# A change to a kernel

A Trainium2 kernel in Tile for eight cores. Each change is traced through the code before it is run; then its result is given, and at the end why.

## The inputs

From the reference program:

~~~python
kernel_name = 'mk_seq_preln_d1_jaxref_r8_80a1b8'
~~~

The reference program's inputs, by name, type and shape, before any split over the cores:

~~~text
L0_attn_x: bfloat16 [8, 512, 128]
L0_attn_Wq: bfloat16 [128, 128]
L0_attn_bq: bfloat16 [128]
L0_attn_Wk: bfloat16 [128, 128]
L0_attn_bk: bfloat16 [128]
L0_attn_Wv: bfloat16 [128, 128]
L0_attn_bv: bfloat16 [128]
L0_attn_Wo: bfloat16 [128, 128]
L0_attn_bo: bfloat16 [128]
L0_ffn_Wr: bfloat16 [8, 128]
L0_ffn_br: bfloat16 [8]
L0_ffn_W1: bfloat16 [8, 512, 128]
L0_ffn_b1: bfloat16 [8, 512]
L0_ffn_W2: bfloat16 [8, 128, 512]
L0_ffn_b2: bfloat16 [8, 128]
L0_ffn_gamma: bfloat16 [128]
L0_ffn_beta: bfloat16 [128]
~~~

## The kernel

This version passes the check below.

~~~python
import contextlib
import ml_dtypes
import numpy as np
import concourse.bass as bass
import concourse.tile as tile
from concourse import mybir
F32 = mybir.dt.float32
BF = mybir.dt.bfloat16
I32 = mybir.dt.int32
U32 = mybir.dt.uint32
ALU = mybir.AluOpType
AF = mybir.ActivationFunctionType
AX = mybir.AxisListType
ET = mybir.EngineType
PSUM = bass.MemoryType.PSUM
SCALE = float(1.0 / np.sqrt(8.0))
EPS = 1e-5
SAFE = 60.0
UNSCALED = (8,8,8,4)
def input_shard_spec():
    m = ("core_a", "core_b", "hbm")
    return {
        "L0_attn_x": (m, None, None),
        "L0_ffn_W1": (m, None, None),
        "L0_ffn_W2": (m, None, None),
        "L0_ffn_b1": (m, None),
    }
class Plan:
    CAPS = {"s": 3, "o": 3, "v": 2, "y": 2, "x": 8}
    QUEUES = ("PE", "ACT", "DVE", "POOL")
    def __init__(self, slots):
        self.slots, self.tasks, self.held = slots, [], {}
    def add(self, eng, dur, fn, deps=(), prio=0, cat=None, nb=1, slot=None):
        engs = (eng,) if isinstance(eng, str) else eng
        durs = (dur,) if isinstance(dur, (int, float)) else dur
        t = dict(engs=engs, durs=durs, fn=fn, deps=list(deps), prio=prio, cat=cat, nb=nb, slot=slot, users=[], fin=None, eng=None, n=len(self.tasks))
        self.tasks.append(t)
        return t
    @staticmethod
    def lat(a, b):
        if a == b:
            return 0 if a == "PE" else 130
        return 200 if a == "PE" else 180 if b == "PE" else 140
    def released(self, holder, k=0):
        if holder is None:
            return 0
        users = holder["users"][k:k + 1] if holder["cat"] == "s" else holder["users"]
        if holder["fin"] is None or any(u["fin"] is None for u in users):
            return None
        return max([holder["fin"]] + [u["fin"] + 180 for u in users])
    def run(self):
        free = dict.fromkeys(self.QUEUES, 0)
        slots = {c: [] for c in self.slots}
        banks = [(self.held.get(i), 0) for i in range(8)]
        todo = list(self.tasks)
        while todo:
            best = None
            for t in todo:
                if any(d["fin"] is None for d in t["deps"]):
                    continue
                at, pick = 0, []
                if t["slot"]:
                    h = slots[t["slot"]]
                    if len(h) >= self.slots[t["slot"]]:
                        at = self.released(h[-self.slots[t["slot"]]])
                        if at is None:
                            continue
                if t["cat"]:
                    known = sorted((r, i) for i, r in enumerate(self.released(*b) for b in banks) if r is not None)
                    if len(known) < t["nb"]:
                        continue
                    pick = [i for _, i in known[:t["nb"]]]
                    at = max(at, known[t["nb"] - 1][0])
                    mine = [self.released(*b) for b in banks if b[0] and b[0]["cat"] == t["cat"]]
                    cap = self.CAPS[t["cat"]]
                    if t["cat"] == "s" and t["prio"] < -3 + 30 * 0.001:
                        cap = 5
                    if t["cat"] == "o":
                        nxt = next((o for o in todo if o["cat"] == "s"), None)
                        cap = 6 if nxt is None else 3
                    over = len(mine) + t["nb"] - cap
                    if over > 0:
                        rel = sorted(r for r in mine if r is not None)
                        if len(rel) < over:
                            continue
                        at = max(at, rel[over - 1])
                opt = None
                for e, d in zip(t["engs"], t["durs"]):
                    es = self.QUEUES if e == "ALL" else () if e == "NET" else (e,)
                    b = max([at] + [free[x] for x in es] + [w["fin"] + self.lat(w["eng"], e) for w in t["deps"]])
                    if opt is None or b + d < opt[1]:
                        opt = (b, b + d, e, es)
                key = (opt[0], t["prio"], t["n"])
                if best is None or key < best[0]:
                    best = (key, t, opt, pick)
            assert best is not None, [t["n"] for t in todo]
            _, t, (b, f, e, es), pick = best
            t["start"], t["fin"], t["eng"], t["banks"] = b, f, e, pick
            for x in es:
                free[x] = f
            for k, i in enumerate(pick):
                banks[i] = (t, k)
            if t["slot"]:
                slots[t["slot"]].append(t)
            todo.remove(t)
        for t in sorted(self.tasks, key=lambda t: (t["start"], t["n"])):
            t["fn"](t)
def kernel(tc, ins, outs):
    nc = tc.nc
    out = outs[0]
    I = {k[3:]: v for k, v in ins.items()}
    x = I["attn_x"]
    V, G, A, T = nc.vector, nc.gpsimd, nc.scalar, nc.tensor
    tab = np.zeros((128, 280), np.float32)
    tab[:, 0:128] = np.eye(128)
    for p in range(128):
        tab[p, 128 + 8 * (p // 8):128 + 8 * (p // 8) + 8] = 1.0
        tab[p, 256 + p // 8] = 1.0
        tab[p, 272:280] = np.arange(8)
    tab_d = nc.inline_tensor(tab, name="tabd")
    idb_d = nc.inline_tensor(np.eye(128).astype(ml_dtypes.bfloat16), name="idbd")
    with contextlib.ExitStack() as st:
        cp = st.enter_context(tc.tile_pool(name="const", bufs=1))
        wk = st.enter_context(tc.tile_pool(name="work", bufs=4))
        wk3 = st.enter_context(tc.tile_pool(name="work3", bufs=4))
        wp = st.enter_context(tc.tile_pool(name="wprob", bufs=8))
        bank = st.enter_context(tc.tile_pool(name="bank", bufs=1, space=PSUM))
        B = [bank.tile([128, 512], F32, name=f"bank{i}") for i in range(8)]
        def view(i, shape=(128, 512), dt=F32):
            n = int(np.prod(shape[1:]))
            ap = B[i][:].bitcast(BF)[:, 0:n] if dt == BF else B[i][:, 0:n]
            return ap.rearrange("p (a b) -> p a b", b=shape[2]) if len(shape) == 3 else ap
        x_sb = cp.tile([128, 4, 128], BF, name="x_sb")
        nc.sync.dma_start(out=x_sb[:, 0:2, :], in_=x[0, 0:256, :].rearrange("(p c) d -> p c d", p=128))
        nc.scalar.dma_start(out=x_sb[:, 2:4, :], in_=x[0, 256:512, :].rearrange("(c p) d -> p c d", p=128))
        identb = cp.tile([128, 128], BF, name="identb")
        nc.sync.dma_start(out=identb[:], in_=idb_d[:, :])
        wsm = cp.tile([128, 4, 128], BF, name="wsm")
        nc.sync.dma_start(out=wsm[:, 1, :], in_=I["attn_Wk"][:, :])
        nc.scalar.dma_start(out=wsm[:, 0, :], in_=I["attn_Wq"][:, :])
        A.preload_act_table_set("natural_log_exp_and_others")
        bqk = cp.tile([128, 2], BF, name="bqk")
        nc.gpsimd.dma_start(out=bqk[:, 1:2], in_=I["attn_bk"][:].rearrange("(p o) -> p o", o=1))
        nc.gpsimd.dma_start(out=bqk[:, 0:1], in_=I["attn_bq"][:].rearrange("(p o) -> p o", o=1))
        nc.sync.dma_start(out=wsm[:, 2, :], in_=I["attn_Wv"][:, :])
        cst = cp.tile([128, 280], F32, name="cst")
        nc.sync.dma_start(out=cst[:], in_=tab_d[:, :])
        W1s = cp.tile([128, 4, 128], BF, name="W1s")
        nc.sync.dma_start(out=W1s[:], in_=I["ffn_W1"][0].rearrange("(fi p) d -> p fi d", p=128))
        W2s = cp.tile([128, 512], BF, name="W2s")
        nc.sync.dma_start(out=W2s[:], in_=I["ffn_W2"][0])
        def bcast(name, ap, n):
            t = cp.tile([128, n], BF, name=name)
            nc.sync.dma_start(out=t[:], in_=ap.partition_broadcast(128))
            return t
        bvB = bcast("bvB", I["attn_bv"][:], 128)
        b1r = cp.tile([4, 128], BF, name="b1r")
        nc.sync.dma_start(out=b1r[:], in_=I["ffn_b1"][0].rearrange("(fi p) -> fi p", p=128))
        nc.sync.dma_start(out=wsm[:, 3, :], in_=I["attn_Wo"][:, :])
        wr = cp.tile([8, 128], BF, name="wr")
        nc.sync.dma_start(out=wr[:], in_=I["ffn_Wr"][:, :])
        br = cp.tile([8, 1], BF, name="br")
        nc.sync.dma_start(out=br[:], in_=I["ffn_br"][:].rearrange("(p o) -> p o", o=1))
        boB = bcast("boB", I["attn_bo"][:], 128)
        b2p = cp.tile([128, 128], BF, name="b2p")
        G.memset(b2p[:], 0.0)
        nc.sync.dma_start(out=b2p[0:8, :], in_=I["ffn_b2"][:, :])
        gammaB = bcast("gammaB", I["ffn_gamma"][:], 128)
        betaB = bcast("betaB", I["ffn_beta"][:], 128)
        identf = cst[:, 0:128]
        hmask = cst[:, 256:272]
        iota8 = cst[:, 272:280]
        warm = cp.tile([128, 512], BF, name="warm")
        V.memset(warm[:], 0.0)
        epst = cp.tile([128, 1], F32, name="epst")
        G.memset(epst[:], EPS)
        onesb = cp.tile([128, 128], BF, name="onesb")
        G.memset(onesb[:], 1.0)
        Va = cp.tile([128, 4, 16, 9], BF, name="Va")
        G.memset(Va[:], 1.0)
        mhalf = cp.tile([128, 1], F32, name="mhalf")
        G.memset(mhalf[:], -0.5)
        econst = cp.tile([128, 1], F32, name="econst")
        G.memset(econst[:], float(np.e))
        xas, rbps = [], []
        for i in range(4):
            t = cp.tile([128, 128], F32, name=f"xa{i}")
            G.memset(t[:, 127:128], 1.0)
            xas.append(t)
            t = cp.tile([128, 128], BF, name=f"rbp{i}")
            G.memset(t[:], 0.0)
            rbps.append(t)
        aslow = cp.tile([128, 4, 16, 8], BF, name="aslow")
        G.memset(aslow[:], 0.0)
        Kzs = [cp.tile([128, 512], BF, name=f"Kz{h}") for h in range(16)]
        ybufs = [cp.tile([128, 128], BF, name=f"yb{c}") for c in range(4)]
        everys = [cp.tile([64, 8, 256] if c > 1 else [128, 8, 128], BF, name=f"every{c}") for c in range(4)]
        wown = [cp.tile([128, 512], BF, name=f"wown{i}") for i in range(2)]
        W1T = cp.tile([128, 8, 512], BF, name="W1T")
        W2T = cp.tile([128, 8, 512], BF, name="W2T")
        cc = st.enter_context(tc.collective(replica_groups=[list(range(8))], shared_outs=[W1T[:], W2T[:]] + [e[:] for e in everys], sems=6))
        def share(i, dst, src, pairs=False):
            if pairs:
                cc.remote_dma_broadcast_einops(dst, src, remote_sem=cc.sems[i], repeat="R (p t) f -> S p R (t f)", sizes={"t": 2})
            else:
                cc.remote_dma_broadcast_einops(dst, src, remote_sem=cc.sems[i], repeat="R p f -> S p R f")
            cc.wait_inc(cc.sems[i], 16, acquire=[dst])
        st1 = cp.tile([128, 4, 6], F32, name="st1")
        mv1 = cp.tile([128, 4, 2], F32, name="mv1")
        rs1 = cp.tile([128, 4], F32, name="rs1")
        xn = cp.tile([128, 4, 128], BF, name="xn")
        bqkf = cp.tile([128, 2], F32, name="bqkf")
        G.tensor_copy(out=bqkf[:], in_=bqk[:])
        WT = cp.tile([128, 4, 128], BF, name="WT")
        xnT = cp.tile([128, 512], BF, name="xnT")
        KT = cp.tile([128, 512], BF, name="KT")
        QT = cp.tile([128, 512], BF, name="QT")
        with tc.manual_schedule(engines={ET.PE, ET.DVE, ET.Activation}):
            pd = view(7)
            for _ in range(7):
                T.matmul(pd, lhsT=warm[:, 0:128], rhs=warm[:], start=True, stop=True)
            for a in range(2):
                cs = slice(2 * a, 2 * a + 2)
                for c in (2 * a, 2 * a + 1):
                    V.bn_stats(out=st1[:, c, :], in_=x_sb[:, c, :])
                for c in (2 * a, 2 * a + 1):
                    V.bn_aggr(out=mv1[:, c, :], in_=st1[:, c, :])
                A.activation(rs1[:, cs], mv1[:, cs, 1], AF.Ln, bias=epst[:])
                A.activation(rs1[:, cs], rs1[:, cs], AF.Exp, scale=-0.5)
            pw = view(0, (128, 2, 128), BF)
            for i in range(2):
                T.transpose(pw[:, i, :], wsm[:, i, :], identb[:])
            A.copy(WT[:, 0:2, :], pw)
            pxs = []
            for a in range(2):
                px = view(1 + a, (128, 256), BF)
                pxs.append(px)
                for c in (2 * a, 2 * a + 1):
                    V.tensor_scalar(out=xn[:, c, :], in0=x_sb[:, c, :], scalar1=mv1[:, c, 0:1], scalar2=rs1[:, c:c + 1], op0=ALU.subtract, op1=ALU.mult)
                    T.transpose(px[:, 128 * (c % 2):128 * (c % 2) + 128], xn[:, c, :], identb[:])
            for a in range(2):
                V.tensor_copy(out=xnT[:, 256 * a:256 * a + 256], in_=pxs[a])
            pk = [view(i, (128, 256)) for i in (3, 5)]
            pq = [view(i, (128, 256)) for i in (4, 6)]
            for a in range(2):
                for o, i in ((pk, 1), (pq, 0)):
                    T.matmul(o[a], lhsT=WT[:, i, :], rhs=xnT[:, 256 * a:256 * a + 256], start=True, stop=True)
        W1p = cp.tile([128, 4, 128], BF, name="W1p")
        WrT = cp.tile([128, 8], F32, name="WrT")
        blkb = cp.tile([128, 128], BF, name="blkb")
        qsq = cp.tile([128, 2, 512], BF, name="qsq")
        unsafe_i = cp.tile([128, 1], I32, name="unsafe_i")
        xb = cp.tile([128, 4, 128], F32, name="xb")
        nmx = cp.tile([128, 2], F32, name="nmx")
        wrp = cp.tile([8, 128], F32, name="wrp")
        wrf = cp.tile([8, 128], F32, name="wrf")
        sfl = cp.tile([128, 1], BF, name="sfl")
        def slow(t):
            fl = nc.values_load(unsafe_i[0:1, 0:1], min_val=0, max_val=1, skip_runtime_bounds_check_because="0/1 flag")
            with tc.If(fl != 0):
                with tc.For_i(0, 16, 1) as h:
                    Ks = wk.tile([128, 512], BF, name="sKz")
                    V.tensor_scalar(out=Ks[:], in0=KT[:], scalar1=hmask[:, bass.ds(h, 1)], scalar2=None, op0=ALU.mult)
                    for c in range(4):
                        s = view(t["banks"][0])
                        T.matmul(s[:], lhsT=QT[:, c * 128:(c + 1) * 128], rhs=Ks[:], start=True, stop=True)
                        m = wk.tile([128, 1], F32, name="sm")
                        V.reduce_max(out=m[:], in_=s[:], axis=AX.X)
                        nm = wk.tile([128, 1], F32, name="snm")
                        V.tensor_scalar(out=nm[:], in0=m[:], scalar1=-SCALE, scalar2=None, op0=ALU.mult)
                        Ps = wk.tile([128, 512], BF, name="sP")
                        A.activation(Ps[:], s[:], AF.Exp, scale=SCALE, bias=nm[:])
                        pt = view(t["banks"][1], (128, 4, 128), BF)
                        for kt in range(4):
                            T.transpose(pt[:, kt, :], Ps[:, kt * 128:(kt + 1) * 128], identb[:])
                        PT = wk.tile([128, 4, 128], BF, name="sPT")
                        V.tensor_copy(out=PT[:], in_=pt[:])
                        o = view(t["banks"][2], (128, 9))
                        for kt in range(4):
                            T.matmul(o[:], lhsT=PT[:, kt, :], rhs=Va[:, kt, bass.ds(h, 1), :].rearrange("p o k -> p (o k)"), start=(kt == 0), stop=(kt == 3))
                        r = wk.tile([128, 1], F32, name="sr")
                        V.reciprocal(r[:], o[:, 8:9])
                        V.tensor_scalar(out=aslow[:, c, bass.ds(h, 1), :].rearrange("p o k -> p (o k)"), in0=o[:, 0:8], scalar1=r[:], scalar2=None, op0=ALU.mult)
        plan = Plan({"P": 8, "hs": 4})
        add = plan.add
        downs = []
        EITHER, RELU, WCP = ("DVE", "ACT"), (600, 480), (335, 480)
        H = {}
        def ps(key, t, shape=(128, 512), dt=F32):
            H[key] = view(t["banks"][0], shape, dt)
            return H[key]
        Qz = [cp.tile([128, 128], BF, name=f"Qz{h}") for h in range(16)]
        kts, qts = [], []
        for a in range(2):
            kts.append(add("ACT", 358, lambda _, a=a: A.activation(KT[:, 256 * a:256 * a + 256], pk[a], AF.Identity, bias=bqkf[:, 1:2]), prio=-9))
            if a == 0:
                qz = [add("DVE", 260, lambda _: V.tensor_scalar(out=Qz[0][:], in0=pq[0][:, 0:128], scalar1=bqkf[:, 0:1], scalar2=hmask[:, 0:1], op0=ALU.add, op1=ALU.mult), prio=-9)]
            qts.append(add("DVE", 393, lambda _, a=a: V.tensor_scalar(out=QT[:, 256 * a:256 * a + 256], in0=pq[a], scalar1=bqkf[:, 0:1], scalar2=None, op0=ALU.add), prio=(-8.9, 0.5)[a]))
            plan.held[3 + 2 * a] = dict(cat=None, fin=0, users=kts[-1:])
            plan.held[4 + 2 * a] = dict(cat=None, fin=0, users=([] if a else qz) + qts[-1:])
        t_kt, t_qt = kts[1], qts[1]
        for h in range(1, 16):
            qz.append(add("DVE", 160, lambda _, h=h: V.tensor_scalar(out=Qz[h][:], in0=QT[:, 0:128], scalar1=hmask[:, h:h + 1], scalar2=None, op0=ALU.mult), [qts[0]], prio=-1 + h * 0.4))
        masks = [add("DVE", 265, lambda _, h=h: V.tensor_scalar(out=Kzs[h][:], in0=KT[:], scalar1=hmask[:, h:h + 1], scalar2=None, op0=ALU.mult), [t_kt, qz[15]], prio=3 + h * 0.1) for h in range(16)]
        def f_pvv(t):
            pvv = ps("pvv", t, (128, 4, 128))
            for c in range(4):
                T.matmul(pvv[:, c, :], lhsT=xnT[:, c * 128:(c + 1) * 128], rhs=WT[:, 2, :], start=True, stop=True)
        def f_va(_):
            V.tensor_tensor(out=Va[:, :, :, 0:8], in0=H["pvv"][:].rearrange("p c (h e) -> p c h e", e=8),
                            in1=bvB[:].rearrange("p (h e) -> p h e", e=8).unsqueeze(1).to_broadcast([128, 4, 16, 8]), op=ALU.add)
        def f_pw2(i):
            return lambda t: T.transpose(ps("pw%d" % i, t, (128, 128), BF), wsm[:, i, :], identb[:])
        wo_here = add("NET", 800, lambda _: None)
        t_wt = {}
        for i in (2, 3):
            t = add("PE", 66, f_pw2(i), [wo_here] if i == 3 else [], prio=1 if i == 2 else 3, cat="o")
            t_wt[i] = add("DVE", 131, lambda _, i=i: V.tensor_copy(out=WT[:, i, :], in_=H["pw%d" % i]), [t], prio=0.1 if i == 2 else 3)
            t["users"] = [t_wt[i]]
        t_pvv = add("PE", 264, f_pvv, [t_wt[2]], prio=1, cat="o")
        t_va = add("DVE", 602, f_va, [t_pvv], prio=0.5)
        t_pvv["users"] = [t_va]
        def f_w1p(_):
            G.tensor_tensor(out=W1p[:, :, 0:127], in0=W1s[:, :, 0:127], in1=W1s[:, :, 127:128].to_broadcast([128, 4, 127]), op=ALU.subtract)
        def f_pb1(t):
            pb1 = ps("pb1", t, (128, 4), BF)
            T.transpose(pb1[:], b1r[:], identb[0:4, 0:4])
        def f_tr(i):
            def f(t):
                p = ps("pt%d" % i, t, (128, 4, 128), BF)
                for j in range(4):
                    T.transpose(p[:, j, :], W1p[:, j, :] if i == 0 else W2s[:, 128 * j:128 * j + 128], identb[:])
            return f
        def cpy(t, out, in_):
            if t["eng"] == "DVE":
                V.tensor_copy(out=out, in_=in_)
            else:
                A.copy(out, in_)
        t_w1p = add("POOL", 1105, f_w1p, prio=1)
        t_xb = add("POOL", 990, lambda _: G.tensor_tensor(out=xb[:], in0=x_sb[:], in1=boB[:].unsqueeze(1).to_broadcast([128, 4, 128]), op=ALU.add), prio=9)
        t_pb1 = add("PE", 13, f_pb1, prio=2, cat="o")
        t_pb1c = add("DVE", 70, lambda _: V.tensor_copy(out=W1p[:, :, 127], in_=H["pb1"][:]), [t_pb1], prio=2)
        t_pb1["users"] = [t_pb1c]
        for i in (1, 0):
            t = add("PE", 264, f_tr(i), [t_w1p, t_pb1c] if i == 0 else [], prio=2, cat="o")
            t_tr = t
            t2 = add(EITHER, WCP, lambda t, i=i: cpy(t, wown[i][:], H["pt%d" % i][:].rearrange("p i f -> p (i f)")), [t], prio=2)
            t["users"] = [t2]
            H["wtr", i] = t_tr
            t_sh = add("POOL", 150, lambda _, i=i: share(i, (W1T if i == 0 else W2T)[:], wown[i][:]), [t2], prio=0)
            H["sh", i] = add("NET", 5500, lambda _: None, [t_sh])
        t_bk = add("POOL", 230, lambda _: G.tensor_copy(out=blkb[:], in_=cst[:, 128:256]), prio=3)
        rm = []
        for i in range(2):
            t_q = add("POOL", 1107, lambda _, i=i: G.tensor_tensor(out=qsq[:, i, :], in0=(QT, KT)[i][:], in1=(QT, KT)[i][:], op=ALU.mult), prio=3)
            t_pn = add("PE", 264, lambda t, i=i: T.matmul(ps(("pn", i), t)[:], lhsT=blkb[:], rhs=qsq[:, i, :], start=True, stop=True), [t_bk, t_q], prio=3, cat="o")
            t_rm = add("DVE", 600, lambda _, i=i: V.reduce_max(out=nmx[:, i:i + 1], in_=H["pn", i][:], axis=AX.X), [t_pn], prio=3)
            t_pn["users"] = [t_rm]
            rm.append(t_rm)
        t = add("DVE", 70, lambda _: V.tensor_tensor(out=nmx[:, 0:1], in0=nmx[:, 0:1], in1=nmx[:, 1:2], op=ALU.mult), rm, prio=3)
        t = add("DVE", 70, lambda _: V.tensor_scalar(out=sfl[:], in0=nmx[:, 0:1], scalar1=(SAFE / SCALE) ** 2, scalar2=None, op0=ALU.is_le), [t], prio=3)
        t_pf = add("PE", 13, lambda t: T.matmul(ps("pf", t)[:, 0:1], lhsT=onesb[:], rhs=sfl[:], start=True, stop=True), [t], prio=3, cat="o")
        t_uns = add("DVE", 66, lambda _: V.tensor_scalar(out=unsafe_i[:], in0=H["pf"][:, 0:1], scalar1=127.5, scalar2=None, op0=ALU.is_lt), [t_pf], prio=3)
        t_pf["users"] = [t_uns]
        def f_wr(_):
            G.tensor_copy(out=wrf[:], in_=wr[:])
            G.tensor_scalar(out=wrp[:, 0:127], in0=wrf[:, 0:127], scalar1=wrf[:, 127:128], scalar2=None, op0=ALU.subtract)
            G.tensor_copy(out=wrp[:, 127:128], in_=br[:])
        t_wr = add("POOL", 1200, f_wr, prio=4)
        t_pwr = add("PE", 13, lambda t: T.transpose(ps("pwr", t, (128, 8))[:], wrp[:], identf[0:8, 0:8]), [t_wr], prio=4, cat="o")
        t_wrT = add("DVE", 73, lambda _: V.tensor_copy(out=WrT[:], in_=H["pwr"][:]), [t_pwr], prio=4)
        t_pwr["users"] = [t_wrT]
        def f_score(c, h):
            def f(t):
                s = ps(("sc", c, h), t, (128, 4, 128))
                for kt in range(4):
                    T.matmul(s[:, kt, :], lhsT=(Kzs[h] if c else KT)[:, kt * 128:(kt + 1) * 128], rhs=QT[:, c * 128:(c + 1) * 128] if c else Qz[h][:], start=True, stop=True)
            return f
        def f_exp(c, h):
            def f(_):
                P = H["P", c, h] = wp.tile([128, 4, 128], BF, name="P")
                A.activation(P[:], H["sc", c, h][:], AF.Exp, scale=SCALE)
            return f
        def f_pv(c, h):
            def f(t):
                if h == 0:
                    ps(("pv", c), t, (128, 16, 9))
                for kt in range(4):
                    T.matmul(H["pv", c][:, h, :], lhsT=H["P", c, h][:, kt, :], rhs=Va[:, kt, h, :], start=(kt == 0), stop=(kt == 3))
            return f
        def chain(c, last):
            N = {}
            p0 = 1 + c * 0.01
            def tile_(n, shape, dt=F32, pool=wk):
                N[n] = pool.tile(list(shape), dt, name=n)
                return N[n]
            def dve(dur, fn, deps, prio=p0):
                return add("DVE", dur, lambda _: fn(), deps, prio)
            pvt = H["t_pv", c]
            t_rec = dve(165, lambda: V.reciprocal(tile_("rec", (128, 16))[:], H["pv", c][:, :, 8]), [pvt])
            t_at = dve(202, lambda: V.tensor_tensor(out=tile_("at", (128, 16, 8), BF)[:], in0=H["pv", c][:, :, 0:8], in1=N["rec"][:].unsqueeze(2).to_broadcast([128, 16, 8]), op=ALU.mult), [t_rec])
            H["t_pv0", c]["users"] = [t_rec, t_at]
            t_cp = dve(202, lambda: V.copy_predicated(N["at"][:].rearrange("p h e -> p (h e)"), unsafe_i[:].to_broadcast([128, 128]), aslow[:, c].rearrange("p h e -> p (h e)")), [t_at, H["slow"]])
            def pe(dur, fn, deps, cat="o", prio=-4):
                return add("PE", dur, fn, deps, prio, cat=cat)
            t_pt = pe(66, lambda t: T.transpose(ps(("pt", c), t, (128, 128), BF)[:], N["at"][:].rearrange("p h e -> p (h e)"), identb[:]), [t_cp])
            t_aT = dve(131, lambda: V.tensor_copy(out=tile_("aT", (128, 128), BF)[:], in_=H["pt", c][:]), [t_pt])
            t_pt["users"] = [t_aT]
            t_po = pe(66, lambda t: T.matmul(ps(("po", c), t, (128, 128))[:], lhsT=N["aT"][:], rhs=WT[:, 3, :], start=True, stop=True), [t_aT, t_wt[3]])
            t_x1 = dve(202, lambda: V.tensor_tensor(out=tile_("x1", (128, 128))[:], in0=H["po", c][:], in1=xb[:, c, :], op=ALU.add), [t_po, t_xb])
            t_po["users"] = [t_x1]
            def ln(xname, pre, dep):
                t = dve(202, lambda: V.bn_stats(out=tile_(pre + "s6", (128, 6))[:], in_=N[xname][:]), [dep])
                t_mv = dve(75, lambda: V.bn_aggr(out=tile_(pre + "mv", (128, 2))[:], in_=N[pre + "s6"][:]), [t])
                if last:
                    t = add("ACT", 188, lambda _: A.activation(tile_(pre + "rt", (128, 1))[:], N[pre + "mv"][:, 1:2], AF.Ln, bias=epst[:]), [t_mv], -1)
                    t = add("ACT", 94, lambda _: A.activation(tile_(pre + "rs", (128, 1))[:], N[pre + "rt"][:], AF.Exp, scale=-0.5), [t], -1)
                else:
                    t = dve(69, lambda: V.tensor_scalar(out=tile_(pre + "rt", (128, 1))[:], in0=N[pre + "mv"][:, 1:2], scalar1=EPS, scalar2=None, op0=ALU.add), [t_mv])
                    t = add("POOL", 505, lambda _: G.tensor_tensor(out=tile_(pre + "rs", (128, 1))[:], in0=N[pre + "rt"][:], in1=mhalf[:], op=ALU.pow), [t], 0)
                return t_mv, t
            _, t_rs = ln("x1", "a", t_x1)
            xa = xas[c]
            t_xa = dve(256, lambda: V.tensor_scalar(out=xa[:, 0:127], in0=N["x1"][:, 0:127], scalar1=N["amv"][:, 0:1], scalar2=N["ars"][:], op0=ALU.subtract, op1=ALU.mult), [t_rs])
            t_xn2 = add("POOL", 763, lambda _: G.tensor_scalar(out=tile_("xn2", (128, 128))[:], in0=N["x1"][:], scalar1=N["amv"][:, 0:1], scalar2=N["ars"][:], op0=ALU.subtract, op1=ALU.mult), [t_rs], 3)
            t_x1b = add("POOL", 381, lambda _: G.tensor_tensor(out=tile_("x1b", (128, 128))[:], in0=N["x1"][:], in1=betaB[:], op=ALU.add), [t_x1], 4)
            t_pxa = pe(130, lambda t: T.transpose(ps(("pxa", c), t, (128, 128))[:], xa[:], identf), [t_xa])
            t_xaTb = dve(131, lambda: V.tensor_copy(out=tile_("xaTb", (128, 128), BF)[:], in_=H["pxa", c][:]), [t_pxa])
            t_xaT = dve(198, lambda: V.tensor_copy(out=tile_("xaT", (128, 128))[:], in_=H["pxa", c][:]), [t_xaTb])
            t_pxa["users"] = [t_xaT]
            t_pl = pe(30, lambda t: T.matmul(ps(("pl", c), t, (128, 8))[:], lhsT=N["xaT"][:], rhs=WrT[:], start=True, stop=True), [t_xaT, t_wrT])
            t_lg = dve(73, lambda: V.tensor_copy(out=tile_("lg", (128, 8))[:], in_=H["pl", c][:]), [t_pl])
            t_pl["users"] = [t_lg]
            t_mx = dve(77, lambda: V.max(out=tile_("mx", (128, 8))[:], in_=N["lg"][:]), [t_lg])
            t_nd = dve(69, lambda: V.tensor_tensor(out=tile_("nd", (128, 1))[:], in0=N["mx"][:, 1:2], in1=N["mx"][:, 0:1], op=ALU.subtract), [t_mx])
            if last:
                t_ex = add("ACT", 94, lambda _: A.activation(tile_("ex", (128, 1))[:], N["nd"][:], AF.Exp), [t_nd], -1)
            else:
                t_ex = add("POOL", 505, lambda _: G.tensor_tensor(out=tile_("ex", (128, 1))[:], in0=econst[:], in1=N["nd"][:], op=ALU.pow), [t_nd], 0)
            t_ix = dve(77, lambda: V.max_index(out=tile_("ix", (128, 8), U32)[:], in_max=N["mx"][:], in_values=N["lg"][:]), [t_mx])
            t_ixf = dve(70, lambda: V.tensor_copy(out=tile_("ixf", (128, 2))[:], in_=N["ix"][:, 0:2]), [t_ix])
            t_o1 = dve(130, lambda: V.tensor_scalar(out=tile_("o1", (128, 8))[:], in0=iota8, scalar1=N["ixf"][:, 1:2], scalar2=None, op0=ALU.is_equal), [t_ixf])
            t_od = dve(130, lambda: V.scalar_tensor_tensor(out=tile_("od", (128, 8))[:], in0=iota8, scalar=N["ixf"][:, 0:1], in1=N["o1"][:], op0=ALU.is_equal, op1=ALU.subtract), [t_o1])
            t_e1 = dve(69, lambda: V.tensor_scalar(out=tile_("e1", (128, 1))[:], in0=N["ex"][:], scalar1=1.0, scalar2=None, op0=ALU.add), [t_ex])
            t_w0 = dve(75, lambda: V.reciprocal(tile_("w0", (128, 1))[:], N["e1"][:]), [t_e1])
            rbp = rbps[c]
            t_rw = dve(130, lambda: V.scalar_tensor_tensor(out=tile_("rw", (128, 8))[:], in0=N["od"][:], scalar=N["w0"][:], in1=N["o1"][:], op0=ALU.mult, op1=ALU.add), [t_od, t_w0])
            t_rb = add("POOL", 100, lambda _: G.tensor_copy(out=rbp[:, 0:8], in_=N["rw"][:]), [t_rw], 2)
            q0 = 4 + c * 0.1
            t_prt = pe(66, lambda t: T.transpose(ps(("prt", c), t, (128, 128), BF)[:], rbp[:], identb[:]), [t_rb], prio=q0)
            t_rT = dve(131, lambda: V.tensor_copy(out=tile_("rT", (128, 128), BF)[:], in_=H["prt", c][:]), [t_prt], prio=q0)
            t_prt["users"] = [t_rT]
            npost = UNSCALED[c]
            t_z = t_xn2
            t_xr = {}
            if npost == 8:
                t_b2 = pe(66, lambda t: T.matmul(ps(("b2", c), t, (128, 128))[:], lhsT=N["rT"][:], rhs=b2p[:], start=True, stop=True), [t_rT], prio=q0)
                t_z = dve(202, lambda: V.tensor_tensor(out=tile_("z", (128, 128))[:], in0=H["b2", c][:], in1=N["xn2"][:], op=ALU.add), [t_b2, t_xn2], prio=q0)
                t_b2["users"] = [t_z]
            else:
                for a in range(npost, 8, 4):
                    es = list(range(a, min(a + 4, 8)))
                    def f_pr(t, es=es):
                        pr = ps(("pr", c, es[0]), t, (128, 4, 128))
                        for i, e in enumerate(es):
                            T.matmul(pr[:, i, :], lhsT=rbp[:, e:e + 1].to_broadcast([128, 128]), rhs=identb[:], start=True, stop=True)
                    def f_xr(es=es):
                        n = len(es)
                        xr = N["xr", es[0]] = wk.tile([128, 4, 128], BF, name=f"xr{es[0]}")
                        V.tensor_tensor(out=xr[:, 0:n, :], in0=H["pr", c, es[0]][:, 0:n, :], in1=N["xaTb"][:].unsqueeze(1).to_broadcast([128, n, 128]), op=ALU.mult)
                    t_pr = pe(67 * len(es), f_pr, [t_rb])
                    t = dve(70 + 133 * len(es), f_xr, [t_pr, t_xaTb])
                    t_pr["users"] = [t]
                    for i, e in enumerate(es):
                        t_xr[e] = (t, es[0], i)
                def f_b2(t):
                    ps(("Yp", c), t, (128, 128))
                    T.matmul(H["Yp", c][:], lhsT=N["rT"][:], rhs=b2p[:], start=True, stop=False, skip_group_check=True)
            groups = [list(range(a, min(a + 4, npost))) for a in range(0, npost, 4)]
            prev = None
            for e in range(8):
                def f_up(t, e=e):
                    hp = ps(("hp", c, e), t, (128, 4, 128))
                    for i in range(4):
                        T.matmul(hp[:, i, :], lhsT=W1T[:, e, 128 * i:128 * i + 128], rhs=N["xaTb"][:] if e < npost else N["xr", t_xr[e][1]][:, t_xr[e][2], :], start=True, stop=True)
                def f_relu(t, e=e):
                    hs = wk3.tile([128, 4, 128], BF, name="hs")
                    N["hs", e] = hs
                    if t["eng"] == "DVE":
                        V.tensor_scalar(out=hs[:], in0=H["hp", c, e][:], scalar1=0.0, scalar2=None, op0=ALU.max)
                    else:
                        A.activation(hs[:], H["hp", c, e][:], AF.Relu)
                grp = next((g for g in groups if e in g), [])
                if e == npost:
                    t_b2 = prev = pe(66, f_b2, [t_rT] + ([prev] if prev else []), "y", q0)
                def f_down(t, e=e, grp=grp):
                    if not grp:
                        for i in range(4):
                            T.matmul(H["Yp", c][:], lhsT=N["hs", e][:, i, :], rhs=W2T[:, e, 128 * i:128 * i + 128], start=False, stop=(e == 7 and i == 3), skip_group_check=True)
                        return
                    if e == grp[0]:
                        ps(("Y", c, e), t, (128, 4, 128))
                    for i in range(4):
                        T.matmul(H["Y", c, grp[0]][:, e - grp[0], :], lhsT=N["hs", e][:, i, :], rhs=W2T[:, e, 128 * i:128 * i + 128], start=(i == 0), stop=(i == 3))
                back = [downs[-4]] if len(downs) >= 4 else []
                t_up = pe(270, f_up, [t_xr[e][0] if e in t_xr else t_xaTb, H["sh", 0]] + back, "o", q0 + 0.01 * e + 0.005)
                t_re = add(EITHER, RELU, f_relu, [t_up], 2 + q0 + 0.01 * e, slot="hs")
                t_up["users"] = [t_re]
                t_dn = add("PE", 270, f_down, [t_re, H["sh", 1]] + ([prev] if prev else []), q0 + 0.01 * e, cat="y" if grp and e == grp[0] else None)
                t_re["users"] = [t_dn]
                downs.append(t_dn)
                prev = t_dn
                if grp and e == grp[0]:
                    t_own = t_dn
                if grp and e == grp[-1]:
                    for g in grp:
                        t_z = dve(263, lambda g=g, k=grp[0]: V.scalar_tensor_tensor(out=N["z"][:] if "z" in N else tile_("z", (128, 128))[:], in0=H["Y", c, k][:, g - k, :], scalar=N["rw"][:, g:g + 1], in1=N["xn2" if g == 0 and npost < 8 else "z"][:], op0=ALU.mult, op1=ALU.add), [t_dn, t_z, t_rw], prio=q0 - 2)
                        t_own["users"].append(t_z)
            if npost < 8:
                t_z = dve(202, lambda: V.tensor_tensor(out=N["z"][:] if npost else tile_("z", (128, 128))[:], in0=H["Yp", c][:], in1=N["z" if npost else "xn2"][:], op=ALU.add), [prev, t_z])
                t_b2["users"] = [t_z]
            t_mv, t_rs = ln("z", "b", t_z)
            t_zc = dve(263, lambda: V.scalar_tensor_tensor(out=tile_("zc", (128, 128))[:], in0=N["z"][:], scalar=N["bmv"][:, 0:1], in1=gammaB[:], op0=ALU.subtract, op1=ALU.mult), [t_mv])
            t_y = dve(263, lambda: V.scalar_tensor_tensor(out=ybufs[c][:], in0=N["zc"][:], scalar=N["brs"][:], in1=N["x1b"][:], op0=ALU.mult, op1=ALU.add), [t_zc, t_rs, t_x1b])
            def f_out(_):
                share(2 + c, everys[c][:], ybufs[c][:], c > 1)
                if c > 1:
                    dst = out[:, 128 * c:128 * c + 128, :].rearrange("b (p t) d -> p b (t d)", t=2)
                else:
                    dst = out[:, 0:256, :].rearrange("b (p c) d -> c p b d", c=2)[c]
                nc.sync.dma_start(out=dst, in_=everys[c][:])
            add("POOL", 150, f_out, [t_y], 0)
        H["slow"] = add("ALL", 1000, slow, [t_uns], prio=-9, cat="x", nb=3)
        for c in range(4):
            prev_pv = None
            for h in range(16):
                u = 16 * c + h
                t_s = add("PE", 270, f_score(c, h), [masks[h] if c else qz[h], t_kt, t_qt][:3 if c else 2] + ([t_s] if u else []), prio=-3 + u * 0.001, cat="s")
                t_e = add("ACT", 480, f_exp(c, h), [t_s] + [H["slow"]] * (u == 16), prio=-2 + u * 0.001, slot="P")
                t_s["users"].append(t_e)
                if u == 0:
                    for i in range(2):
                        H["wtr", i]["deps"].append(t_s)
                t_v = add("PE", 102, f_pv(c, h), [t_e, t_va] + ([prev_pv] if prev_pv else []), prio=0.5, cat="v" if h == 0 else None)
                t_e["users"] = [t_v]
                if h == 0:
                    H["t_pv0", c] = t_v
                prev_pv = t_v
                if u == 12:
                    H["t_pv6"] = t_v
            H["t_pv", c] = prev_pv
        H["slow"]["deps"].append(H["t_pv6"])
        for c in range(4):
            chain(c, c == 3)
        with tc.manual_schedule(engines={ET.PE, ET.DVE, ET.Activation, ET.Pool}):
            plan.run()
~~~

## The check

Each version is built for the chip and then run in the instruction-level simulator with its race detector on. The run must end, and the outputs must be finite and agree with the reference within bounds. A version can fail by a data race, a semaphore race, a deadlock, NaN or inf, wrong values, a read of memory that it has not written, or a refusal by the build. The simulator fills memory that was never written with NaN and refuses most reads of bytes that still belong to an earlier tile. Tile gives a tile its slot at its first write; tiles of one tag take their slots in the order in which the code first writes them, while other ready work may be reordered; a deadlock over slots is found when the kernel is built.

## Change 1, to the kernel above

~~~diff
--- before.py
+++ after.py
@@ -301,7 +301,7 @@
         t_kt, t_qt = kts[1], qts[1]
         for h in range(1, 16):
             qz.append(add("DVE", 160, lambda _, h=h: V.tensor_scalar(out=Qz[h][:], in0=QT[:, 0:128], scalar1=hmask[:, h:h + 1], scalar2=None, op0=ALU.mult), [qts[0]], prio=-1 + h * 0.4))
-        masks = [add("DVE", 265, lambda _, h=h: V.tensor_scalar(out=Kzs[h][:], in0=KT[:], scalar1=hmask[:, h:h + 1], scalar2=None, op0=ALU.mult), [t_kt, qz[15]], prio=3 + h * 0.1) for h in range(16)]
+        masks = [add("POOL" if h >= 16 else "DVE", 1105 if h >= 16 else 265, lambda _, h=h: (G if h >= 16 else V).tensor_scalar(out=Kzs[h][:], in0=KT[:], scalar1=hmask[:, h:h + 1], scalar2=None, op0=ALU.mult), [t_kt, qz[15]], prio=3 + h * 0.1) for h in range(16)]
         def f_pvv(t):
             pvv = ps("pvv", t, (128, 4, 128))
             for c in range(4):
@@ -349,18 +349,18 @@
             H["wtr", i] = t_tr
             t_sh = add("POOL", 150, lambda _, i=i: share(i, (W1T if i == 0 else W2T)[:], wown[i][:]), [t2], prio=0)
             H["sh", i] = add("NET", 5500, lambda _: None, [t_sh])
-        t_bk = add("POOL", 230, lambda _: G.tensor_copy(out=blkb[:], in_=cst[:, 128:256]), prio=3)
+        t_bk = add("POOL", 230, lambda _: G.tensor_copy(out=blkb[:], in_=cst[:, 128:256]), prio=-2)
         rm = []
         for i in range(2):
-            t_q = add("POOL", 1107, lambda _, i=i: G.tensor_tensor(out=qsq[:, i, :], in0=(QT, KT)[i][:], in1=(QT, KT)[i][:], op=ALU.mult), prio=3)
-            t_pn = add("PE", 264, lambda t, i=i: T.matmul(ps(("pn", i), t)[:], lhsT=blkb[:], rhs=qsq[:, i, :], start=True, stop=True), [t_bk, t_q], prio=3, cat="o")
-            t_rm = add("DVE", 600, lambda _, i=i: V.reduce_max(out=nmx[:, i:i + 1], in_=H["pn", i][:], axis=AX.X), [t_pn], prio=3)
+            t_q = add("POOL", 1107, lambda _, i=i: G.tensor_tensor(out=qsq[:, i, :], in0=(QT, KT)[i][:], in1=(QT, KT)[i][:], op=ALU.mult), [(t_qt, t_kt)[i]], prio=-2)
+            t_pn = add("PE", 264, lambda t, i=i: T.matmul(ps(("pn", i), t)[:], lhsT=blkb[:], rhs=qsq[:, i, :], start=True, stop=True), [t_bk, t_q], prio=-2, cat="o")
+            t_rm = add("DVE", 600, lambda _, i=i: V.reduce_max(out=nmx[:, i:i + 1], in_=H["pn", i][:], axis=AX.X), [t_pn], prio=-2)
             t_pn["users"] = [t_rm]
             rm.append(t_rm)
-        t = add("DVE", 70, lambda _: V.tensor_tensor(out=nmx[:, 0:1], in0=nmx[:, 0:1], in1=nmx[:, 1:2], op=ALU.mult), rm, prio=3)
-        t = add("DVE", 70, lambda _: V.tensor_scalar(out=sfl[:], in0=nmx[:, 0:1], scalar1=(SAFE / SCALE) ** 2, scalar2=None, op0=ALU.is_le), [t], prio=3)
-        t_pf = add("PE", 13, lambda t: T.matmul(ps("pf", t)[:, 0:1], lhsT=onesb[:], rhs=sfl[:], start=True, stop=True), [t], prio=3, cat="o")
-        t_uns = add("DVE", 66, lambda _: V.tensor_scalar(out=unsafe_i[:], in0=H["pf"][:, 0:1], scalar1=127.5, scalar2=None, op0=ALU.is_lt), [t_pf], prio=3)
+        t = add("DVE", 70, lambda _: V.tensor_tensor(out=nmx[:, 0:1], in0=nmx[:, 0:1], in1=nmx[:, 1:2], op=ALU.mult), rm, prio=-2)
+        t = add("DVE", 70, lambda _: V.tensor_scalar(out=sfl[:], in0=nmx[:, 0:1], scalar1=(SAFE / SCALE) ** 2, scalar2=None, op0=ALU.is_le), [t], prio=-2)
+        t_pf = add("PE", 13, lambda t: T.matmul(ps("pf", t)[:, 0:1], lhsT=onesb[:], rhs=sfl[:], start=True, stop=True), [t], prio=-2, cat="o")
+        t_uns = add("DVE", 66, lambda _: V.tensor_scalar(out=unsafe_i[:], in0=H["pf"][:, 0:1], scalar1=127.5, scalar2=None, op0=ALU.is_lt), [t_pf], prio=-2)
         t_pf["users"] = [t_uns]
         def f_wr(_):
             G.tensor_copy(out=wrf[:], in_=wr[:])
@@ -546,7 +546,7 @@
                 if h == 0:
                     H["t_pv0", c] = t_v
                 prev_pv = t_v
-                if u == 12:
+                if u == 6:
                     H["t_pv6"] = t_v
             H["t_pv", c] = prev_pv
         H["slow"]["deps"].append(H["t_pv6"])
~~~

### Trace

1. Hunks in order.
 - Masks: the engine becomes `"POOL" if h >= 16 else "DVE"`, for `Kzs[0..15]`.
 - Safety chain: `t_bk` (`blkb`), `t_q` (`qsq`), `t_pn` (one "o" bank each), `t_rm` (`nmx`), `sfl`, `t_pf` (one "o" bank) and `t_uns` (`unsafe_i`) go from prio 3 to -2. `t_q` also gains the dep `(t_qt, t_kt)[i]`.
 - The gate `H["t_pv6"]` is taken at `u == 6` instead of 12. It is a dep of `H["slow"]` (cat "x", three banks, all queues).
 - No semaphore, tag or shape changes.

2. Masks. The loop is `for h in range(16)`, so h = 0, 7 and 15 all give `h >= 16` false. Engine, duration 265 and function `V.tensor_scalar` are what they were. The POOL arm is dead, and no new GpSimd operand appears.

3. `t_bk`. It reads `cst[:, 128:256]`, whose DMA is issued far above `plan.run()`, and writes `blkb`. `t_pn` lists `t_bk` as a dep, so its matmul is emitted later. Tile tracks the DMA-to-GpSimd read. Moving it earlier exposes no unwritten byte.

4. `t_q`. Question: can the raised priority emit the read of `QT` or `KT` before its write? `run` emits functions by `sorted(... (t["start"], t["n"]))`, so an early read would precede the write in trace order and read unwritten bytes. For i = 0 the source is `QT[:]`, all 512 columns. `t_kt, t_qt = kts[1], qts[1]` name only the second halves.
 The first halves are `kts[0]` and `qts[0]`. `kts[0]` has prio -9 and a lower n than `kts[1]`, and both are without deps on ACT, so at equal start times `kts[0]` goes first. On DVE `qts[0]` has prio -8.9 and `qts[1]` 0.5, and both are ready from time 0. `Qz[0]` runs 0 to 260 and `qts[0]` runs 260 to 653; `qts[1]` comes later. Both halves therefore start before `t_q`, which starts after `fin` plus 140. The added dep closes this.

5. Rough POOL order. `t_w1p` starts at 0 beside `t_bk` (prio -2), so `t_bk` now goes first, 0 to 230, and `t_w1p` runs 230 to 1335. `qts[1]` is behind several `Qz` tasks, near 1100 to 1700, so `t_q` cannot start at 1335. `f_wr` (prio 4) or another ready task fills that place, then the two `t_q` follow. The shares can be delayed by about two `t_q`, some 2.2 µs. Question: can that break the exchange? `H["sh", i]` depends on `t_sh`, `t_up` on `H["sh", 0]` and `t_down` on `H["sh", 1]`, so every reader of `W1T` and `W2T` is emitted after its `share` with `wait_inc(..., acquire=[dst])`. All cores run the same plan, and each share has its own `cc.sems[i]`. It costs time only.

6. The PSUM of the chain. `t_pn` and `t_pf` are "o" with one bank each, and `users` are set to `t_rm` and `t_uns`. `released` returns None until those have `fin`, so no later holder is emitted before the reduction reads the bank. Both matmuls are `start=True, stop=True`. The Trainium skill's page on PSUM says such a first matmul clears the bits of its bank and quadrants; the bank's earlier holder has finished by then, so no open group is hurt.

7. The gate. Slow's body reads `KT`, `QT`, `hmask`, `identb` and `Va`, and writes `aslow`. `Va` comes from `t_va`. `t_v` for u = 6 has deps `[t_e, t_va]` and `prev_pv`, so `t_va` is emitted before slow. `KT` and `QT` are complete through `t_uns`, `t_pf`, `sfl`, `rm`, `t_pn` and `t_q`. `unsafe_i` is written by `t_uns`, a direct dep. `aslow` is zeroed by the memset above. Every input precedes the earlier block.

8. Readers of slow's result. `copy_predicated` depends on `[t_at, H["slow"]]`, so it is emitted after. `t_at` writes `at` first. If slow runs before P·V of c = 0 has finished, it touches only its three picked banks.
 Question: could one of those be the live "pv" bank? That holder's `users` are `t_rec` and `t_at`, neither with a `fin` while the head-15 product is missing, so `released` gives None and the bank is not picked. A score bank is likewise held until its exp has `fin`.

9. Planner deadlock. Exps from u = 16 need slow, so scores u = 16 on may pile up to the cap of 5 (prio below -2.97 means u < 30). Worst case: 5 score banks plus the c = 0 "pv" bank leave two, and slow needs three.
 P·V for u = 0..15 does not need slow, nor do `t_rec` and `t_at`, so that bank is eventually released: 8 - 5 = 3. Preparatory "o" holders (`pw`, `pvv`, `pb1`, `pt`, `pn`, `pf`, `pwr`) are released by DVE or ACT work that does not need slow. The chain's `t_pt` needs `t_cp`, hence slow, so it cannot hold a bank early. The assert on `best` is not reached here; an earlier gate only loosens it.

10. Later stages under a shifted schedule. For "P", 8 planned slots equal `wprob` bufs=8, and the "P" tag is first written by exps on one engine. For "hs", slots 4 equal bufs=4, and `back = [downs[-4]]` keeps ups within four downs, so relus always find a slot and free their "o" banks; the "y" and "v" requests then find one. Chain tags in `wk` get at most one tile per c, so at most four against bufs=4. The slow-only tags are used only inside the loop. No slot cycle shows.

11. P tiles live across the `If`. Exps up to u = 15 may precede it with products after it. With a gate on u = 12 the tiles of u = 13..15 could also straddle; with u = 6 more may, up to eight. `slow` allocates no "P" tile and writes no `H["P", ...]`, so their bytes stay, and Tile orders the accesses by trace.

12. Values. The flag arithmetic is unaltered: `blkb` sums squares per head, `is_le` and `is_lt` are the same. `nmx` columns 0 and 1 are both written before the product, through `rm`. The exchange and output are untouched.

13. Weighing. The riskiest new access is the early GpSimd read of `QT` and `KT`, closed by `[(t_qt, t_kt)[i]]` with the first halves ahead on the same queue. The earlier slow block is closed by `t_va` in `t_v`'s deps and by `released`. What remains is a planner or build surprise from a different order. The forecast is a pass.

Verdict before the run: it passes the check (chance of passing: 88 in 100).

### Result

The version passed the check.

## Why change 1 passed

A near version read memory that it had not written, or went out of bounds:

~~~text
concourse.bass_interp.WorkerFailure: Worker process crashed during simulation: 1 (exit code 1), 2 (exit code 1), 3 (exit code 1), 4 (exit code 1), 5 (exit code 1), 6 (exit code 1), 7 (exit code 1), 8 (exit code 1)
Worker 1 raised RuntimeError: Attempt to read data for sbuf tensor QT_224 (id: 72) accessed memory that's uninitialized
(The other workers' errors are in this exception's `raised`, and on stderr.)
~~~

From that version to this one:

~~~diff
--- before.py
+++ after.py
@@ -353,5 +353,5 @@
         rm = []
         for i in range(2):
-            t_q = add("POOL", 1107, lambda _, i=i: G.tensor_tensor(out=qsq[:, i, :], in0=(QT, KT)[i][:], in1=(QT, KT)[i][:], op=ALU.mult), prio=-2)
+            t_q = add("POOL", 1107, lambda _, i=i: G.tensor_tensor(out=qsq[:, i, :], in0=(QT, KT)[i][:], in1=(QT, KT)[i][:], op=ALU.mult), [(t_qt, t_kt)[i]], prio=-2)
             t_pn = add("PE", 264, lambda t, i=i: T.matmul(ps(("pn", i), t)[:], lhsT=blkb[:], rhs=qsq[:, i, :], start=True, stop=True), [t_bk, t_q], prio=-2, cat="o")
             t_rm = add("DVE", 600, lambda _, i=i: V.reduce_max(out=nmx[:, i:i + 1], in_=H["pn", i][:], axis=AX.X), [t_pn], prio=-2)
~~~

The place that could most easily have broken is the squaring of `QT` and of `KT` into `qsq`, raised from prio 3 to -2. `Plan.run` picks the task with the smallest (begin, prio, n) and emits the functions sorted by planned start, so for `t_q`, which takes no slot and no bank, only a listed dep, or a queue that happens to be busy, keeps the read after its writer. In the near version `t_q` has no deps. After `t_bk` the Pool queue takes it at prio -2, ahead of `t_w1p` at prio 1, with a planned start of about 230, while `qts[0]` on DVE starts no earlier than 260, after `Qz[0]`. The read of `QT` is thus emitted before any write, and the message names exactly that: `QT_224` "accessed memory that's uninitialized". In this version `[(t_qt, t_kt)[i]]` puts the read after `kts[1]` or `qts[1]`. Those name only the second halves; the first halves start earlier on the same planned queue through prio -8.9 against 0.5, and through the lower n on ACT. In the passing kernel `t_q` had no dep either: prio 3 put it behind `t_w1p` (1105, prio 1) and `t_bk` (230) on Pool, at a planned start of about 1335, so timing alone protected it. The rule comes from the code and the message.

The trace in hindsight. The forecast was right, and step 4 decided it, including the half-tile question. Step 5 is right that `t_bk` goes first, and its "near 1100 to 1700" for `qts[1]` holds: with `qts[0]` ending at 653, `t_wt[2]` (131, prio 0.1) goes first while the `Qz` tasks wait out the 130 of `lat`, and then come those of lower prio than 0.5 (h = 1 to 3, the last at 0.2), so `qts[1]` runs from about 653 + 131 + 3 x 160 = 1264 to 1657. The step is wrong that no `t_q` can start at 1335: that holds for i = 0 only. For i = 1 the dep is `t_kt`, which ends on ACT near 716, so that `t_q` is ready when `t_w1p` ends and takes the place at prio -2, ahead of `f_wr`. Step 9 is wrong that the exps from u = 16 on need slow: `[H["slow"]] * (u == 16)` gives that dep to u = 16 alone, so later exps may be planned before slow and hold "P" slots, which the step does not count. It rests on a bank count, not on a full run of the planner; the pass settles that the assert and slots hold when the kernel is built, and the earlier gate in the simulator. The chip was not run.

To carry over. When a hand planner emits instructions by planned start, check for every task whose priority is raised that each planned producer of its operands, including producers of the other half of a tile, is listed as a dep or is sure to start ahead of a listed dep.
